# Moving the second-half output finishing of the previous expert within the Vector engine's expert loop

A Trainium2 kernel in raw Bass, reviewed for correctness before it was run.

## The reference

~~~python
import numpy as np
import jax
import jax.numpy as jnp
def _softmax(x, axis=-1):
    return jax.nn.softmax(x, axis=axis)
def _gelu(x):
    return jax.nn.gelu(x, approximate=True)
def _silu(x):
    return jax.nn.silu(x)
def _sigmoid(x):
    return jax.nn.sigmoid(x)
def _layernorm(x, axis=-1, eps=1e-05):
    m = jnp.mean(x, axis=axis, keepdims=True)
    v = jnp.var(x, axis=axis, keepdims=True)
    return (x - m) / jnp.sqrt(v + eps)
def _scatter_add(tgt, idx, src, axis=0):
    return tgt.at[idx].add(src)
def _segment_sum(src, seg, n):
    return jax.ops.segment_sum(src, seg, n)
kernel_name = 'mk_gnn_ffn_d1_gnn_r8_915514'
def setup_inputs(seed: int=0):
    np.random.seed(seed)
    _w = jnp.asarray
    def _rec_inputs():
        import jax
        import jax.numpy as jnp
        _gk = jax.random.key(seed)
        x = -0.0002117 + 1 * jax.random.normal(jax.random.fold_in(_gk, 1), (6250, 256), jnp.float32)
        _s = jax.random.randint(jax.random.fold_in(_gk, 2), (50000,), 0, 6250, jnp.int32)
        _d = jax.random.randint(jax.random.fold_in(_gk, 3), (50000,), 0, 6250, jnp.int32)
        _loop = jnp.arange(6250, dtype=jnp.int32)
        src = jnp.concatenate([_s, _d, _loop])
        dst = jnp.concatenate([_d, _s, _loop])
        _o = jnp.argsort(dst, stable=True)
        src = src[_o]
        dst = dst[_o]
        return (x, src, dst)
    x, src, dst = _rec_inputs()
    def _L0_gnn_setup():
        import jax, jax.numpy as jnp
        import numpy as np
        N_NODES = 12500
        NUM_FEATS = 256
        DIM = 256
        N_EDGES = 40000
        BN_EPS = 1e-05
        key = jax.random.key(seed)
        ks = jax.random.split(key, 16)
        x = jax.random.normal(ks[0], (N_NODES, NUM_FEATS), dtype=jnp.float32)
        edge_index = jax.random.randint(ks[1], (2, N_EDGES), 0, N_NODES, dtype=jnp.int64)
        s = 0.02
        inp = {'x': x, 'edge_index': edge_index}
        inp['W1a'] = jax.random.normal(ks[2], (NUM_FEATS, DIM), dtype=jnp.float32) * s
        inp['b1a'] = jnp.zeros((DIM,), jnp.float32)
        inp['W1b'] = jax.random.normal(ks[3], (DIM, DIM), dtype=jnp.float32) * s
        inp['b1b'] = jnp.zeros((DIM,), jnp.float32)
        inp['g1'] = jnp.ones((DIM,), jnp.float32)
        inp['be1'] = jnp.zeros((DIM,), jnp.float32)
        inp['W2a'] = jax.random.normal(ks[4], (DIM, DIM), dtype=jnp.float32) * s
        inp['b2a'] = jnp.zeros((DIM,), jnp.float32)
        inp['W2b'] = jax.random.normal(ks[5], (DIM, DIM), dtype=jnp.float32) * s
        inp['b2b'] = jnp.zeros((DIM,), jnp.float32)
        inp['g2'] = jnp.ones((DIM,), jnp.float32)
        inp['be2'] = jnp.zeros((DIM,), jnp.float32)
        inp['W3a'] = jax.random.normal(ks[6], (DIM, DIM), dtype=jnp.float32) * s
        inp['b3a'] = jnp.zeros((DIM,), jnp.float32)
        inp['W3b'] = jax.random.normal(ks[7], (DIM, DIM), dtype=jnp.float32) * s
        inp['b3b'] = jnp.zeros((DIM,), jnp.float32)
        inp['g3'] = jnp.ones((DIM,), jnp.float32)
        inp['be3'] = jnp.zeros((DIM,), jnp.float32)
        return inp
    _L0_gnn_all = _L0_gnn_setup()
    _L0_gnn_in = {k: v for k, v in _L0_gnn_all.items() if k in ('W1a', 'b1a', 'W1b', 'b1b', 'g1', 'be1', 'W2a', 'b2a', 'W2b', 'b2b', 'g2', 'be2', 'W3a', 'b3a', 'W3b', 'b3b', 'g3', 'be3')}
    del _L0_gnn_all
    def _L0_ffn_setup():
        import math
        import jax, jax.numpy as jnp
        import numpy as np
        CAPACITY_FACTOR = 1.25
        key = jax.random.key(seed)
        ks = jax.random.split(key, 5)
        B, L, D, F, E = (8, 1024, 256, 1024, 8)
        h = jax.random.normal(ks[0], (B, L, D), dtype=jnp.float32)
        gate_w = jax.random.normal(ks[1], (D, E), dtype=jnp.float32) * 0.02
        gate_b = jnp.zeros((E,), dtype=jnp.float32)
        w1 = jax.random.normal(ks[2], (E, D, F), dtype=jnp.float32) * (1.0 / math.sqrt(D))
        b1 = jnp.zeros((E, F), dtype=jnp.float32)
        w2 = jax.random.normal(ks[3], (E, F, D), dtype=jnp.float32) * (1.0 / math.sqrt(F))
        b2 = jnp.zeros((E, D), dtype=jnp.float32)
        return {'h': h, 'gate_w': gate_w, 'gate_b': gate_b, 'w1': w1, 'b1': b1, 'w2': w2, 'b2': b2}
    _L0_ffn_all = _L0_ffn_setup()
    _L0_ffn_in = {k: v for k, v in _L0_ffn_all.items() if k in ('gate_w', 'gate_b', 'w1', 'b1', 'w2', 'b2')}
    del _L0_ffn_all
    return {'x': x, 'src': src, 'dst': dst, 'L0_gnn_W1a': _L0_gnn_in['W1a'], 'L0_gnn_b1a': _L0_gnn_in['b1a'], 'L0_gnn_W1b': _L0_gnn_in['W1b'], 'L0_gnn_b1b': _L0_gnn_in['b1b'], 'L0_gnn_g1': _L0_gnn_in['g1'], 'L0_gnn_be1': _L0_gnn_in['be1'], 'L0_gnn_W2a': _L0_gnn_in['W2a'], 'L0_gnn_b2a': _L0_gnn_in['b2a'], 'L0_gnn_W2b': _L0_gnn_in['W2b'], 'L0_gnn_b2b': _L0_gnn_in['b2b'], 'L0_gnn_g2': _L0_gnn_in['g2'], 'L0_gnn_be2': _L0_gnn_in['be2'], 'L0_gnn_W3a': _L0_gnn_in['W3a'], 'L0_gnn_b3a': _L0_gnn_in['b3a'], 'L0_gnn_W3b': _L0_gnn_in['W3b'], 'L0_gnn_b3b': _L0_gnn_in['b3b'], 'L0_gnn_g3': _L0_gnn_in['g3'], 'L0_gnn_be3': _L0_gnn_in['be3'], 'L0_ffn_gate_w': _L0_ffn_in['gate_w'], 'L0_ffn_gate_b': _L0_ffn_in['gate_b'], 'L0_ffn_w1': _L0_ffn_in['w1'], 'L0_ffn_b1': _L0_ffn_in['b1'], 'L0_ffn_w2': _L0_ffn_in['w2'], 'L0_ffn_b2': _L0_ffn_in['b2']}
def reference(x, src, dst, L0_gnn_W1a, L0_gnn_b1a, L0_gnn_W1b, L0_gnn_b1b, L0_gnn_g1, L0_gnn_be1, L0_gnn_W2a, L0_gnn_b2a, L0_gnn_W2b, L0_gnn_b2b, L0_gnn_g2, L0_gnn_be2, L0_gnn_W3a, L0_gnn_b3a, L0_gnn_W3b, L0_gnn_b3b, L0_gnn_g3, L0_gnn_be3, L0_ffn_gate_w, L0_ffn_gate_b, L0_ffn_w1, L0_ffn_b1, L0_ffn_w2, L0_ffn_b2):
    import jax
    import jax.numpy as jnp
    def _L0_gnn_ref(x, edge_index, W1a, b1a, W1b, b1b, g1, be1, W2a, b2a, W2b, b2b, g2, be2, W3a, b3a, W3b, b3b, g3, be3):
        import jax, jax.numpy as jnp
        import numpy as np
        N_NODES = 12500
        NUM_FEATS = 256
        DIM = 256
        N_EDGES = 40000
        BN_EPS = 1e-05
        src, dst = (edge_index[0], edge_index[1])
        n = x.shape[0]
        def gin(h, Wa, ba, Wb, bb):
            agg = h + jax.ops.segment_sum(h[src], dst, num_segments=n)
            hid = jax.nn.relu(agg @ Wa + ba)
            return hid @ Wb + bb
        def bn(h, g, b):
            mu = h.mean(axis=0)
            var = h.var(axis=0)
            return (h - mu) * jax.lax.rsqrt(var + BN_EPS) * g + b
        h = bn(jax.nn.relu(gin(x, W1a, b1a, W1b, b1b)), g1, be1)
        h = bn(jax.nn.relu(gin(h, W2a, b2a, W2b, b2b)), g2, be2)
        h = bn(jax.nn.relu(gin(h, W3a, b3a, W3b, b3b)), g3, be3)
        return h
    def _L0_ffn_ref(h, gate_w, gate_b, w1, b1, w2, b2):
        import math
        import jax, jax.numpy as jnp
        import numpy as np
        CAPACITY_FACTOR = 1.25
        B, L, D = h.shape
        E = gate_w.shape[1]
        T = B * L
        C = max(1, math.ceil(CAPACITY_FACTOR * T / E))
        x = h.reshape(T, D)
        logits = x @ gate_w + gate_b
        probs = jax.nn.softmax(logits, axis=-1)
        idx = jnp.argmax(probs, axis=-1)
        prb = jnp.take_along_axis(probs, idx[:, None], axis=1)[:, 0]
        one_hot = jax.nn.one_hot(idx, E, dtype=jnp.float32)
        pos = (jnp.cumsum(one_hot, axis=0) * one_hot).sum(-1).astype(jnp.int32) - 1
        kept = pos < C
        pos_safe = jnp.where(kept, pos, C)
        buf = jnp.zeros((E, C, D), dtype=h.dtype).at[idx, pos_safe].set(x, mode='drop')
        hmid = jax.nn.relu(jnp.einsum('ecd,edf->ecf', buf, w1) + b1[:, None, :])
        ybuf = jnp.einsum('ecf,efd->ecd', hmid, w2) + b2[:, None, :]
        pos_g = jnp.minimum(pos, C - 1)
        y_tok = ybuf[idx, pos_g] * (prb * kept)[:, None]
        y = y_tok.reshape(B, L, D)
        y = jnp.nan_to_num(y, nan=0.0, posinf=10000.0, neginf=-10000.0)
        return y
    edge_index = jnp.stack([src, dst])
    x = x + _L0_gnn_ref(_layernorm(x, axis=-1), edge_index, L0_gnn_W1a, L0_gnn_b1a, L0_gnn_W1b, L0_gnn_b1b, L0_gnn_g1, L0_gnn_be1, L0_gnn_W2a, L0_gnn_b2a, L0_gnn_W2b, L0_gnn_b2b, L0_gnn_g2, L0_gnn_be2, L0_gnn_W3a, L0_gnn_b3a, L0_gnn_W3b, L0_gnn_b3b, L0_gnn_g3, L0_gnn_be3)
    x = x + _L0_ffn_ref(_layernorm(x, axis=-1)[None], L0_ffn_gate_w, L0_ffn_gate_b, L0_ffn_w1, L0_ffn_b1, L0_ffn_w2, L0_ffn_b2)[0]
    return x
_drawn_inputs = setup_inputs
def setup_inputs(seed=0):
    import zlib
    import numpy as np
    out = dict(_drawn_inputs(seed))
    spreads = {'L0_gnn_b1a': (0.0, 0.1),
     'L0_gnn_b1b': (0.0, 0.1),
     'L0_gnn_g1': (1.0, 0.2),
     'L0_gnn_be1': (0.0, 0.1),
     'L0_gnn_b2a': (0.0, 0.1),
     'L0_gnn_b2b': (0.0, 0.1),
     'L0_gnn_g2': (1.0, 0.2),
     'L0_gnn_be2': (0.0, 0.1),
     'L0_gnn_b3a': (0.0, 0.1),
     'L0_gnn_b3b': (0.0, 0.1),
     'L0_gnn_g3': (1.0, 0.2),
     'L0_gnn_be3': (0.0, 0.1),
     'L0_ffn_gate_b': (0.0, 0.1),
     'L0_ffn_b1': (0.0, 0.8),
     'L0_ffn_b2': (0.0, 0.631)}
    factors = {}
    for name, (base, spread) in spreads.items():
        noise = np.random.default_rng([zlib.crc32(name.encode()), seed]).standard_normal(out[name].shape)
        drawn = base * np.exp(spread * noise) if base else spread * noise
        out[name] = jnp.asarray(drawn.astype(out[name].dtype))
    for name, factor in factors.items():
        out[name] = (out[name] * factor).astype(out[name].dtype)
    return out
~~~

## The kernel before

This version passed the check below.

Parts that the change does not touch are left out, as marked.

~~~python
from contextlib import ExitStack
import numpy as np
import concourse.bass as bass
from concourse import mybir
F32 = mybir.dt.float32
F32R = mybir.dt.float32r
I32 = mybir.dt.int32
ALU = mybir.AluOpType
ACT = mybir.ActivationFunctionType
AX = mybir.AxisListType
P = 128
N = 6250
D = 256
HALVES = D // P
E_GNN = 106250
LAYERS = 3
EPS = 1e-5
TILES = -(-N // P)
NPAD = TILES * P
TAIL = N - (TILES - 1) * P
BATCH = 7
BATCHES = TILES // BATCH
SPLIT = BATCHES - 2
ROUTED = ((0, SPLIT * BATCH), (SPLIT * BATCH, TILES))
PAIRS = (BATCH + 1) // 2
CHUNKS = 4
GE = CHUNKS * P
GROUPS = -(-E_GNN // GE)
HALF_GROUPS = 4
SLOTS = HALF_GROUPS * CHUNKS
LOOPS = GROUPS // (2 * HALF_GROUPS)
HID_AT, OUT_AT, TURN_AT, KEEP_AT, ROWS_AT = 1, 3, 5, 4, 6
GROWS = GROUPS // 2
LAST_E = E_GNN - (GROUPS - 1) * GE
NODES_B = 2 * P
LAG = 3
FRONT = LAG * NODES_B
BLOCKS = LOOPS + 2
COLS = FRONT + NPAD + P
ARENA = TILES * (D + 2)
EXPERTS = 8
FF = 1024
FC = FF // P
CAP = -(-5 * N // (4 * EXPERTS))
CT = -(-CAP // P)
CAPP = CT * P
HALF_T = -(-CT // 2)
LAST_M = -(-(CAP - (CT - 1) * P) // 32) * 32
HALF_COLS = (HALF_T * P, (CT - HALF_T - 1) * P + LAST_M)
FINISH_AT = (1, 4)
W_AT = 1
RPAIRS = CT // 2
ROW = D + 2
NO_SLOT = EXPERTS * CAPP
NEG_INF = float("-inf")
SLOW_STEPS = 2 + TILES * 6
assert TILES % BATCH == 0 and GROUPS % (2 * HALF_GROUPS) == 0
assert FRONT + N == (BLOCKS - 1) * NODES_B + TAIL
assert 0 < LAST_E < GE and GROWS <= P and CT % 4 == 0 and HALF_T * P <= 512
def gnn_moe_program(nc, t, out):
    with ExitStack() as ctx:
        def sb(name, shape, dt=F32):
            return ctx.enter_context(nc.sbuf_tensor(name, shape, dt))
        def sem(name):
            return ctx.enter_context(nc.semaphore(name))
        h_dram = [nc.dram_tensor(f"h_dram{i}", (FRONT + NPAD, D), F32, kind="Internal").ap() for i in range(LAYERS)]
        dispatch_dram = nc.dram_tensor("dispatch_dram", (EXPERTS * CAPP, ROW), F32, kind="Internal").ap()
        x_dram = nc.dram_tensor("x_dram", (NPAD, D), F32, kind="Internal").ap()
        at_agg = -(-nc.sbuf_base // 32) * 32
        agg = sb("agg", [P, HALVES, COLS])
        at_x = -(-nc.sbuf_base // 32) * 32
        x_flat = sb("x_flat", [P, TILES * D])
        x_sb = x_flat[:, 0:TILES * D].rearrange("p (t d) -> p t d", d=D)
        at_arena = -(-nc.sbuf_base // 32) * 32
        arena = sb("arena", [P, ARENA])
        tokens = arena[:, 0:TILES * ROW].rearrange("p (t d) -> p t d", d=ROW)
        at = 0
        def carve(words):
            nonlocal at
            at += words
            assert at <= ARENA
            return arena[:, at - words:at]
        rows = carve(SLOTS * (D + 1)).rearrange("p (s d) -> p s d", d=D + 1)
        onehot = carve(2 * GE).rearrange("p (b c n) -> p b c n", b=2, c=CHUNKS)
        prep0 = at
        def carve_prep(dt=F32):
            return carve(2 * GE).bitcast(dt).rearrange("p (q e) -> p q e", q=2)
        src_i, dst_i = carve_prep(I32), carve_prep(I32)
        src_f, dst_f, key_f, rel_f = (carve_prep() for _ in range(4))
        deg_row = arena[0:1, prep0:prep0 + COLS]
        idx_cols = sb("idx_cols", [P, GROUPS * CHUNKS + SLOTS], I32)
        rel_cols = sb("rel_cols", [P, (GROUPS + 1) * CHUNKS])
        dst_cols = sb("dst_cols", [P, GROUPS * CHUNKS])
        idx_now = sb("idx_now", [P, 2, SLOTS], I32)
        base = sb("base", [P, 2])
        any_far = sb("any_far", [P, 1])
        base_row = sb("base_row", [1, GROUPS], I32)
        least_i = sb("least_i", [1, GROUPS], I32)
        late_row = sb("late_row", [1, 3, GROUPS])
        general_f = sb("general_f", [1, 3])
        general_flag = sb("general_flag", [1, 1], I32)
        c_row = sb("c_row", [1, D])
        slow_idx = sb("slow_idx", [P, 1], I32)
        slow_rel = sb("slow_rel", [P, 1])
        ident = sb("ident", [P, P])
        ones = sb("ones", [P, P])
        upto = sb("upto", [P, P])
        blank = sb("blank", [P, ROW])
        iota_i = agg[:, 0, FRONT:FRONT + P].bitcast(I32)
        iota = sb("iota", [P, P])
        eps_col = sb("eps_col", [P, 1])
        w_gnn = sb("w_gnn", [P, LAYERS, 2, HALVES, D])
        gate_w = sb("gate_w", [P, HALVES, EXPERTS])
        gate_b = sb("gate_b", [P, EXPERTS])
        VEC0 = EXPERTS * FC
        PARAMS = 1 + LAYERS * 6 + 2
        CONSTS = 14
        NVEC = VEC0 + LAYERS * 4 * HALVES
        vec_rows = arena[0:NVEC, ARENA - P:]
        assert prep0 + COLS <= ARENA - P and at <= ARENA - P
        vecs = sb("vecs", [P, NVEC])
        partial = sb("partial", [P, 2, D + 1])
# ... lines 123 to 125 left out
        u_stage = fm[:, 2:4].rearrange("p a m b -> p (a m b)").rearrange("p (m n) -> p m n", m=HALVES)
        assert BATCH >= 7
        short = [fm[:, 4], fm[:, 5]]
        bn_st = sb("bn_st", [P, HALVES, BLOCKS, 6])
# ... lines 130 to 133 left out
        TE = TILES * EXPERTS
# ... lines 135 to 143 left out
        W = HALVES * FF
        HM = 2 * FC * HALF_T * P
# ... lines 146 to 151 left out
        bufT_parts = as_parts("bufT_parts", [P, 2, HALVES, CAPP], at_agg + 4 * at_bufT)
        hmid_parts = [as_parts(f"hmid_parts{n}", [P, 2, FC, HALF_T * P], at) for n, at in enumerate((at_x, at_arena))]
        y_out = agg_flat[:, at_y:at_y + CT * D].rearrange("p (c d) -> p c d", c=CT)
        hmid = [flat[:, 0:HM].rearrange("p (o f n) -> p o f n", o=2, f=FC) for flat in (x_flat, arena)]
# ... lines 156 to 159 left out
        finite = fm[:, 0:2].rearrange("p a m b -> p (a m b)").bitcast(I32)
        assert W == FC * D
        def pair_tiles(p):
            return range(2 * p, min(2 * p + 2, BATCH))
        def tok_slot(p, n):
            q = p % 3
            assert FRONT >= 6 * P
            at = agg[:, q, 0:4 * P].rearrange("p (c w) -> p c w", w=D) if q < 2 else agg[:, :, 4 * P:6 * P]
            return at[:, 0:n, :]
        def pair_before(i, p):
            return PAIRS * i + (PAIRS if p == 0 else PAIRS + 1 if p == 3 else p + 1)
        nm_flat = nm[:, :, :].rearrange("p a b -> p (a b)")
        fm_flat = fm[:, :, :, :].rearrange("p a m b -> p (a m b)")
        def route_place(part, k):
            lo, hi = ROUTED[part]
            n = (hi - lo) * EXPERTS
            if part == 0:
                assert 7 * EXPERTS <= P
                return agg[:, 0, FRONT + k * n:FRONT + (k + 1) * n]
            return (nm_flat, fm_flat)[k // 4][:, k % 4 * n:(k % 4 + 1) * n]
        bank = [ctx.enter_context(nc.psum_tensor(f"bank{i}", [P, 512], F32)) for i in range(8)]
# ... lines 181 to 199 left out
        X_TILES = (range(0, 4), range(4, BATCH))
# ... lines 201 to 249 left out
        y_weighted = sem("y_weighted")
        fix = sem("fix")
        y_done = sem("y_done")
        y_cleared = sem("y_cleared")
        x_saved = sem("x_saved")
# ... lines 255 to 260 left out
        def has_second(eng, e):
            return eng.value_load(second[0:1, e:e + 1] if isinstance(e, int) else second[0:1, bass.ds(e, 1)],
                                  min_val=0, max_val=1)
        def skip(eng, semaphore, done, steps):
            eng.wait_ge(semaphore, done)
            eng.sem_inc(semaphore, steps)
        H2 = CT - HALF_T
        def queue_no(i, s):
            return (i, 1) if s == 0 else (i + 1, 0)
# ... lines 270 to 285 left out
        def _(sp):
            sp.wait_ge(cleared, 2)
            for flat, dst in ((t["dst"], dst_i), (t["src"], src_i)):
                sp.dma_start(dst[0:GROWS, 0, :],
                             flat[0:GROWS * GE].rearrange("(p e) -> p e", e=GE)).then_inc(edges_in, 16)
                sp.dma_start(dst[0:GROWS - 1, 1, :],
                             flat[GROWS * GE:(GROUPS - 1) * GE].rearrange("(p e) -> p e", e=GE)).then_inc(edges_in, 16)
                sp.dma_start(dst[GROWS - 1:GROWS, 1, 0:LAST_E],
                             flat[(GROUPS - 1) * GE:E_GNN].rearrange("(p e) -> p e", p=1)).then_inc(edges_in, 16)
            sp.wait_ge(cleared, 3)
            for i in range(BATCHES):
# ... lines 297 to 339 left out
            def load_weights(w, e):
                src = t["L0_ffn_w1" if w == 0 else "L0_ffn_w2"]
                src = src[bass.ds(e, 1)] if not isinstance(e, int) else src[e:e + 1]
                c = HALVES if w == 0 else FC
                sp.dma_start(w_exp[:, w, 1, :].rearrange("p (c n) -> p c n", c=c),
                             src.rearrange("o (c p) n -> (o p) c n", p=P)).then_inc(w_in[w], 16)
            def load_b2(e, s):
                src = t["L0_ffn_b2"][bass.ds(e, 1), :] if not isinstance(e, int) else t["L0_ffn_b2"][e:e + 1, :]
                sp.dma_start(b2_rows[:, s], src.rearrange("o d -> (o d)").partition_broadcast(P)).then_inc(b2_in[s], 16)
            def load_buf(e, s):
# ... lines 350 to 361 left out
            load_b2(1, 1)
            def load_next(i, s, more):
                e = 2 * i + s
                if more:
                    gate(sp, bufT_turned, (e + 1) * CT)
                    gate(sp, numbered, 2 * (e + 1))
# ... lines 368 to 371 left out
                load_weights(1, e + 1)
                if more:
                    sp.wait_ge(y_added, (e + 1) * CT + 2)
                    load_b2(e + 2, s)
# ... lines 376 to 382 left out
        def _(pool):
# ... lines 384 to 450 left out
            def serve(i, s):
                e = 2 * i + s
                gate(pool, numbered, 2 * (e + 1))
                for c in range(CT):
                    if not (isinstance(e, int) and e == 0):
                        gate(pool, result_out[c], 16 * e)
                    pool.indirect_dma_start(
                        xrows[:, c, :], None, x_dram,
                        bass.IndirectOffsetOnAxis(ap=numbers[:, s, c:c + 1], axis=0)).then_inc(xrow_in[c], 16)
                for c in range(CT):
                    if c % 2 == 0:
                        gate(pool, y_done, e * RPAIRS + c // 2 + 1)
                    if c >= HALF_T:
                        gate(pool, xrow_in[c], 16 * (e + 1))
                    pool.indirect_dma_start(
# ... lines 466 to 473 left out
        def _(act):
# ... lines 475 to 485 left out
            act.dma_start(gate_b[:, :], t["L0_ffn_gate_b"].partition_broadcast(P)).then_inc(params_in, 16)
            act.sem_inc(x_in_agg[1], len(X_TILES[1]))
            act.sem_inc(partial_copied, 2)
            act.sem_inc(hid_ready, 1)
# ... lines 490 to 510 left out
            for layer in range(LAYERS):
                width = D + 1 if layer == 0 else D
                def mlp_hid(b, size, is_short=False):
                    to, _, _, banks = places(is_short)
                    if not is_short:
                        gate(act, out_summed, b + 1)
                    gate(act, hid_summed, b + 1)
# ... lines 518 to 521 left out
                def mlp_u(b, size, is_short=False):
                    _, to, _, banks = places(is_short)
                    if not is_short:
                        gate(act, u_kept, b + 1)
                        if layer < LAYERS - 1:
# ... lines 527 to 596 left out
            def weigh(s, e, c):
                gate(act, y_added, e * CT + c + 1 + 2)
                nc.scalar.activation(y_out[:, c, :], y_out[:, c, :], ACT.Copy, scale=weights[:, s, c:c + 1]).then_inc(y_weighted, 1)
            def expert(i, s, last=False):
                e = 2 * i + s
                def hidden(n):
                    if not (isinstance(e, int) and e == 0):
                        gate(act, y_summed, e * CT)
                    cols = HALF_COLS[n]
                    for f in range(FC):
                        q = n * FC + f
                        gate(act, f_summed, e * 2 * FC + q + 1)
                        bias = vecs[:, bass.ds(e * FC + f, 1)] if not isinstance(e, int) else vecs[:, e * FC + f:e * FC + f + 1]
                        nc.scalar.activation(hmid_parts[n][:, 0, f, 0:cols], bank[q % 4][:, 0:cols], ACT.Relu, bias=bias)
                        nc.scalar.activation(hmid[n][:, 1, f, 0:cols], bank[q % 4][:, 0:cols], ACT.Relu, bias=bias).then_inc(f_read, 1)
                more = has_second(act, e)
                hidden(0)
                hi_weights(1, e)
                with act.If(more > 0):
                    hidden(1)
                with act.Else():
                    skip(act, f_read, e * 2 * FC + FC + 4, FC)
                act.end_ifs()
                for c in range(HALF_T):
                    weigh(s, e, c)
                    if c == W_AT and not last:
                        hi_weights(0, e + 1)
                with act.If(more > 0):
                    for c in range(HALF_T, CT):
                        weigh(s, e, c)
                with act.Else():
                    skip(act, y_weighted, e * CT + HALF_T, H2)
                act.end_ifs()
            act.wait_ge(routed, 2)
# ... lines 631 to 638 left out
        def _(pe):
# ... lines 640 to 647 left out
            for a, src in enumerate((src_f, rel_f, dst_f)):
                for q in range(2):
                    for c in range(CHUNKS):
                        ins = pe.transpose(bank[2 * a + q][:, c * GROWS:(c + 1) * GROWS],
                                           src[0:GROWS, q, c * P:(c + 1) * P], ident[0:GROWS, 0:GROWS])
                    ins.then_inc(prep_turned, 1)
            for n, col in enumerate((base[0:GROWS, 0:1], base[0:GROWS, 1:2], any_far[0:GROWS, :])):
                ins = pe.transpose(bank[6][0:1, n * GROWS:(n + 1) * GROWS], col, ident[0:GROWS, 0:GROWS])
            ins.then_inc(prep_turned, 1)
            pe.wait_ge(tables_ready, 2)
# ... lines 658 to 661 left out
            with pe.Fori(0, BATCHES) as i:
                for j in range(BATCH):
                    which = 0 if j in X_TILES[0] else 1
                    pe.wait_ge(x_in_agg[which], i * len(X_TILES[which]) + X_TILES[which].index(j) + 1)
                    pe.sem_inc(gate_passed, 1)
                    pe.wait_ge(x_normed, i * BATCH + j + 1)
                    turn_tile(lambda m: nm[:, j, m * P:(m + 1) * P], j, x_turned)
            for which, tiles in enumerate(X_TILES):
                pe.wait_ge(x_in_agg[which], (BATCHES + 1) * len(tiles))
            pe.wait_ge(params_in, 16 * PARAMS)
            pe.transpose(bank[7][:, 0:NVEC], vec_rows[:, :], ident[0:NVEC, 0:NVEC]).then_inc(vecs_turned, 1)
            pe.wait_ge(vecs_ready, 1)
            general = pe.value_load(general_flag[0:1, 0:1], min_val=0, max_val=1)
            for layer in range(LAYERS):
# ... lines 676 to 687 left out
                def mlp_first(idx, size, is_short=False):
                    b = layer * BLOCKS + idx
                    bank_1 = places(is_short)[3][0]
                    if not is_short:
                        pe.wait_ge(hid_ready, b + 1)
                    for m in range(HALVES):
                        to = bank_1[:, m * NODES_B:m * NODES_B + size]
                        for k in range(HALVES):
                            ins = pe.matmul(to, wgt(layer, 0, k, m), agg[:, k, bass.ds(idx * NODES_B, size)],
                                            start=(k == 0), stop=(layer == 0 and k == HALVES - 1))
                        if layer > 0:
                            ins = pe.matmul(to, c_row[0:1, m * P:(m + 1) * P], deg_row[0:1, bass.ds(idx * NODES_B, size)],
                                            start=False, stop=True)
                    ins.then_inc(hid_summed, 1)
                def mlp_second(idx, size, is_short=False):
                    b = layer * BLOCKS + idx
                    from_hid, _, _, banks = places(is_short)
                    gate(pe, hid_ready, b + 2)
                    if not is_short:
                        gate(pe, u_ready, b + 1)
                    for m in range(HALVES):
# ... lines 709 to 712 left out
                def mlp_turn(idx, size, is_short=False):
                    b = layer * BLOCKS + idx
                    _, from_u, _, banks = places(is_short)
                    if layer < LAYERS - 1:
                        gate(pe, u_ready, b + 2)
                        if not is_short:
                            gate(pe, u_read, b + 1)
                        for c in range(size // P):
# ... lines 721 to 788 left out
            def score(i, meanwhile=None):
                def scores(p):
# ... lines 791 to 793 left out
                    for n, j in enumerate(tiles):
                        for m in range(HALVES):
                            ins = pe.matmul(bank[7][:, bass.ds((i * BATCH + j) * EXPERTS, EXPERTS)],
                                            tok_slot(p, len(tiles))[:, n, m * P:(m + 1) * P], gate_w[:, m, :],
                                            start=(m == 0), stop=(m == HALVES - 1))
                    ins.then_inc(tok_scored, 1)
# ... lines 800 to 806 left out
                turn_tokens(PAIRS - 1)
                if meanwhile is not None:
                    h_turn(meanwhile)
                for p in range(1, PAIRS):
# ... lines 811 to 826 left out
            def turn_buf(i, s, c):
# ... lines 828 to 830 left out
                ins.then_inc(bufT_turned, 1)
            def expert(i, s, last=False):
                e = 2 * i + s
                def first_layer(n):
                    cols = HALF_COLS[n]
                    gate(pe, bufT_copied, e * CT + (CT if n else HALF_T) + 2)
                    for f in range(FC):
                        q = n * FC + f
                        gate(pe, f_read, e * 2 * FC + q + 1)
                        for k in range(HALVES):
                            for a, b in ((0, 0), (0, 1), (1, 0)):
                                ins = pe.matmul(bank[q % 4][:, 0:cols],
                                                w_parts[:, 0, a, k * FF + f * P:k * FF + (f + 1) * P],
                                                bufT_parts[:, b, k, n * HALF_T * P:n * HALF_T * P + cols],
                                                start=(k == 0 and a + b == 0), stop=(k == HALVES - 1 and a == 1))
                        ins.then_inc(f_summed, 1)
                def second_layer(c):
                    n, at = c // HALF_T, c % HALF_T * P
                    if at == 0:
                        gate(pe, f_split, e * 2 * FC + (n + 1) * FC)
                    m = LAST_M if c == CT - 1 else P
                    gate(pe, y_added, e * CT + c + 1)
                    for f in range(FC):
                        for a, b in ((0, 0), (0, 1), (1, 0)):
                            ins = pe.matmul(bank[4 + c % 2][0:m, 0:D], hmid_parts[n][:, a, f, at:at + m],
                                            w_parts[:, 1, b, f * D:(f + 1) * D],
                                            start=(f == 0 and a + b == 0), stop=(f == FC - 1 and a == 1))
                    ins.then_inc(y_summed, 1)
                gate(pe, w_lo[0], e + 1)
                more = has_second(pe, e)
                first_layer(0)
                with pe.If(more > 0):
                    first_layer(1)
                with pe.Else():
                    gate(pe, bufT_copied, (e + 1) * CT + 2)
                    skip(pe, f_summed, e * 2 * FC + FC, FC)
                pe.end_ifs()
                gate(pe, w_lo[1], e + 1)
                if not last:
                    ni, ns = queue_no(i, s)
                    gate(pe, buf_in[ns], 16 * (ni + 1))
                for c in range(HALF_T):
                    if not last:
                        turn_buf(ni, ns, c)
                    second_layer(c)
                with pe.If(more > 0):
                    for c in range(HALF_T, CT):
                        if not last:
                            turn_buf(ni, ns, c)
                        second_layer(c)
                with pe.Else():
                    if not last:
                        for c in range(HALF_T, CT):
                            turn_buf(ni, ns, c)
                    skip(pe, y_summed, e * CT + HALF_T, H2)
                pe.end_ifs()
            pe.wait_ge(buf_in[0], 16)
# ... lines 888 to 895 left out
        def _(dve):
# ... lines 897 to 904 left out
            dve.sem_inc(u_read, 1)
            dve.sem_inc(x_in_agg[0], len(X_TILES[0]))
            dve.sem_inc(tok_copied, PAIRS)
            dve.sem_inc(h_read, PAIRS)
            dve.sem_inc(bufT_copied, 2)
            dve.sem_inc(y_added, 2)
            G = slice(0, GROWS)
# ... lines 912 to 924 left out
            for a, cols in enumerate((idx_cols, rel_cols, dst_cols)):
                for q in range(2):
                    dve.wait_ge(prep_turned, 2 * a + q + 1)
                    to = cols[:, 0:GROUPS * CHUNKS].rearrange("p (g c) -> p c g", c=CHUNKS)[:, :, q * GROWS:(q + 1) * GROWS]
                    turned_edges = bank[2 * a + q][:, 0:CHUNKS * GROWS].rearrange("p (c g) -> p c g", c=CHUNKS)
                    link(dve.tensor_scalar(to, turned_edges, float(FRONT if a == 0 else 0), None, ALU.add))
            link(dve.tensor_copy(rel_cols[:, GROUPS * CHUNKS:], rel_cols[:, 0:CHUNKS]))
# ... lines 932 to 936 left out
            link(dve.tensor_reduce(general_f[:, 0:1], late_row[:, 2, :], AX.X, ALU.max))
            link(dve.tensor_reduce(general_f[:, 1:2], bank[6][0:1, GROUPS:GROUPS + GROWS], AX.X, ALU.max))
            link(dve.tensor_tensor(general_f[:, 2:3], general_f[:, 0:1], general_f[:, 1:2], ALU.max))
            dve.tensor_copy(general_flag[:, :], general_f[:, 2:3]).then_inc(tables_ready, 1)
            dve.wait_ge(tables_ready, 2)
            LN_STEPS = BATCH + 6
# ... lines 943 to 975 left out
            for which, tiles in enumerate(X_TILES):
                dve.wait_ge(x_in_agg[which], (BATCHES + 1) * len(tiles))
            general = dve.value_load(general_flag[0:1, 0:1], min_val=0, max_val=1)
            for j in range(3):
                dve.wait_ge(stored[j], 16 * BATCHES)
            for layer in range(LAYERS):
                def add_window(first, par, done):
                    if layer == 0:
                        counts = deg_row[0:1, bass.ds(first, P)]
                        dve.tensor_tensor(counts, counts, bank[2 + par][0:1, D:D + P], ALU.add)
                    window = agg[:, :, bass.ds(first, P)]
                    dve.tensor_tensor(window, window, bank[2 + par][:, 0:D].rearrange("p (m n) -> p m n", m=HALVES),
                                      ALU.add).then_inc(done, 1)
# ... lines 989 to 993 left out
                def add_sums(g, gl, par):
                    first = dve.value_load(base_row[0:1, bass.ds(gl, 1)], min_val=0, max_val=N - 1)
                    gate(dve, added, g + 2)
                    gate(dve, sums_turned, g + 1 + 2)
                    add_window(FRONT + first, par, added)
                def mlp_keep(idx, size, real, is_short=False):
                    b = layer * BLOCKS + idx
# ... lines 1001 to 1073 left out
            def add_h(i):
                for p in range(PAIRS):
                    n = len(pair_tiles(p))
                    x_pair = x_sb[:, bass.ds(i * BATCH + 2 * p, n), :].rearrange("p a d -> p (a d)")
                    gate(dve, h_turned, i * PAIRS + p + 1)
# ... lines 1079 to 1083 left out
            def copy_tokens(i):
                for p in range(PAIRS):
                    n = len(pair_tiles(p))
                    gate(dve, tok_turned, i * PAIRS + p + 1 + PAIRS)
                    gate(dve, tok_scored, pair_before(i, p))
# ... lines 1089 to 1092 left out
            def route_part(part):
# ... lines 1094 to 1129 left out
                else:
                    link(dve.tensor_tensor(second_f[:, :], r_a[0:1, n - EXPERTS:n], queued[0:1, :], ALU.add))
                    link(dve.tensor_scalar(second_f[:, :], second_f[:, :], float(HALF_T * P), None, ALU.is_gt))
                    link(dve.tensor_copy(second[:, :], second_f[:, :]))
                    link(dve.tensor_tensor(by_tile(r_a), by_tile(r_a), queued[:, :].unsqueeze(1).to_broadcast([P, hi - lo, EXPERTS]), ALU.add))
                link(dve.tensor_tensor(r_a, r_a, r_f, ALU.subtract))
                link(dve.tensor_tensor(r_a, r_a, bank[4][:, 0:n], ALU.add))
                link(dve.tensor_tensor(r_a, r_a, r_e, ALU.mult))
                link(dve.tensor_reduce(row(PLACE), by_tile(r_a), AX.X, ALU.add))
                link(dve.tensor_scalar(row(KEPT), row(PLACE), float(CAP), None, ALU.is_le))
                link(dve.tensor_tensor(row(SENT), row(KEPT), row(REAL), ALU.mult))
                link(dve.scalar_tensor_tensor(out=row(ROW_S), in0=row(CHOICE), scalar=float(CAPP), in1=row(PLACE), op0=ALU.mult, op1=ALU.add))
                link(dve.scalar_tensor_tensor(out=row(ROW_T), in0=row(ROW_S), scalar=-float(NO_SLOT + 1), in1=row(SENT), op0=ALU.add, op1=ALU.mult))
                link(dve.tensor_scalar(scatter_idx[:, lo:hi], row(ROW_T), float(NO_SLOT), None, ALU.add))
                link(dve.tensor_copy(tokens[:, lo:hi, D:D + 1].bitcast(I32), tok_i[:, lo:hi].unsqueeze(2)))
                dve.tensor_copy(tokens[:, lo:hi, D + 1:D + 2], row(PROB).unsqueeze(2)).then_inc(routed, 1)
            add_h(0)
            with dve.Fori(1, SPLIT + 1) as i:
                add_h(i)
                copy_tokens(i - 1)
            route_part(0)
            add_h(BATCHES - 1)
            copy_tokens(BATCHES - 2)
            copy_tokens(BATCHES - 1)
            route_part(1)
            def lo_weights(w, e):
                gate(dve, w_hi[w], e + 1)
                dve.tensor_tensor(w_parts[:, w, 1, :], w_exp[:, w, 1, :], w_parts[:, w, 0, :].bitcast(F32), ALU.subtract).then_inc(w_lo[w], 1)
            def split_buf(i, s, c):
                t_no = (2 * i + s) * CT + c + 1
                turned_tile = bank[6 + c % 2][:, 0:D].rearrange("p (k n) -> p k n", k=HALVES)
                hi, lo = (bufT_parts[:, o, :, c * P:(c + 1) * P] for o in range(2))
                gate(dve, bufT_turned, t_no)
                dve.tensor_copy(hi, turned_tile).then_inc(bufT_hi, 1)
                gate(dve, bufT_hi, t_no)
                dve.tensor_tensor(lo, turned_tile, hi.bitcast(F32), ALU.subtract).then_inc(bufT_copied, 1)
            def finish_pair(i, s, r):
                e = 2 * i + s
                y2 = y_out[:, 2 * r:2 * r + 2, :].rearrange("p c d -> p (c d)")
                x2 = xrows[:, 2 * r:2 * r + 2, :].rearrange("p c d -> p (c d)")
                step = (e * RPAIRS + r) * 3
                gate(dve, y_weighted, e * CT + 2 * r + 2)
                if isinstance(e, int) and step == 0:
                    pass
                else:
                    gate(dve, y_done, e * RPAIRS + r)
                dve.tensor_scalar(finite, y2, 0.0, 0.0, ALU.mult, ALU.is_equal)
                dve.tensor_scalar(safe, y2, 1e4, -1e4, ALU.min, ALU.max).then_inc(fix, 1)
                gate(dve, fix, step + 1)
                dve.scalar_tensor_tensor(out=safe, in0=y2, scalar=NEG_INF, in1=safe, op0=ALU.is_ge, op1=ALU.mult).then_inc(fix, 1)
                gate(dve, fix, step + 2)
                dve.copy_predicated(safe, finite, y2).then_inc(fix, 1)
                gate(dve, fix, step + 3)
                for c in (2 * r, 2 * r + 1):
                    gate(dve, xrow_in[c], 16 * (e + 1))
                dve.tensor_tensor(x2, x2, safe, ALU.add).then_inc(y_done, 1)
            def finish_second(i, s, more):
                e = 2 * i + s
                with dve.If(more > 0):
                    for r in range(HALF_T // 2, RPAIRS):
                        finish_pair(i, s, r)
                with dve.Else():
                    skip(dve, fix, 3 * (e * RPAIRS + HALF_T // 2), 3 * (H2 // 2))
                    skip(dve, y_done, e * RPAIRS + HALF_T // 2, H2 // 2)
                dve.end_ifs()
            def expert(i, s, first=False, last=False):
                e = 2 * i + s
                pi, ps = (i, 0) if s == 1 else (i - 1, 1)
                ni, ns = queue_no(i, s)
                def split_hidden(n, f):
                    cols = HALF_COLS[n]
                    gate(dve, f_read, e * 2 * FC + n * FC + f + 1 + 4)
                    dve.tensor_tensor(hmid_parts[n][:, 1, f, 0:cols], hmid[n][:, 1, f, 0:cols],
                                      hmid_parts[n][:, 0, f, 0:cols].bitcast(F32), ALU.subtract).then_inc(f_split, 1)
                def add_bias(c):
                    gate(dve, y_summed, e * CT + c + 1)
                    if not first and c % 2 == 0:
                        gate(dve, y_done, (e - 1) * RPAIRS + c // 2 + 1)
                    m = LAST_M if c == CT - 1 else P
                    dve.tensor_tensor(y_out[0:m, c, :], bank[4 + c % 2][0:m, 0:D], b2_rows[0:m, s], ALU.add).then_inc(y_added, 1)
                if not first:
                    more_before = has_second(dve, 2 * pi + ps)
                for f in range(FC):
                    split_hidden(0, f)
                    if f == FINISH_AT[0] and not first:
                        for r in range(1, HALF_T // 2):
                            finish_pair(pi, ps, r)
                    if f == FINISH_AT[1] and not first:
                        finish_second(pi, ps, more_before)
                lo_weights(1, e)
                more = has_second(dve, e)
                with dve.If(more > 0):
                    for f in range(FC):
                        split_hidden(1, f)
                with dve.Else():
                    skip(dve, f_split, e * 2 * FC + FC, FC)
                dve.end_ifs()
                gate(dve, b2_in[s], 16 * (i + 1))
                if not last:
                    take_numbers(ni, ns)
                for c in range(HALF_T):
                    if not last:
                        split_buf(ni, ns, c)
                    add_bias(c)
                    if c == W_AT + 1 and not last:
                        lo_weights(0, e + 1)
                if last:
                    for r in range(HALF_T // 2):
                        finish_pair(i, s, r)
                with dve.If(more > 0):
                    for c in range(HALF_T, CT):
                        if not last:
                            split_buf(ni, ns, c)
                        add_bias(c)
                with dve.Else():
                    if not last:
                        for c in range(HALF_T, CT):
                            split_buf(ni, ns, c)
                    skip(dve, y_added, e * CT + HALF_T + 2, H2)
                dve.end_ifs()
                if last:
                    finish_second(i, s, more)
                else:
                    finish_pair(i, s, 0)
            def take_numbers(i, s):
                e = 2 * i + s
                gate(dve, buf_in[s], 16 * (i + 1))
                if not (isinstance(e, int) and e < 2):
                    for c in range(CT):
                        gate(dve, result_out[c], 16 * (e - 1))
                dve.tensor_copy(numbers[:, s, :], buf[:, s, :, D:D + 1].bitcast(I32).rearrange("p c o -> p (c o)")).then_inc(numbered, 1)
                dve.tensor_copy(weights[:, s, :], buf[:, s, :, D + 1:D + 2].rearrange("p c o -> p (c o)")).then_inc(numbered, 1)
            lo_weights(0, 0)
            dve.wait_ge(y_cleared, 1)
            take_numbers(0, 0)
            for c in range(CT):
                split_buf(0, 0, c)
            expert(0, 0, first=True)
            expert(0, 1)
            with dve.Fori(1, EXPERTS // 2 - 1) as i:
                for s in range(2):
                    expert(i, s)
            expert(EXPERTS // 2 - 1, 0)
            expert(EXPERTS // 2 - 1, 1, last=True)
_INS = ["x", "src", "dst"] + [f"L0_gnn_{n}" for l in (1, 2, 3) for n in
                              (f"W{l}a", f"b{l}a", f"W{l}b", f"b{l}b", f"g{l}", f"be{l}")] + \
       [f"L0_ffn_{n}" for n in ("gate_w", "gate_b", "w1", "b1", "w2", "b2")]
def kernel(**inputs):
    import numpy as _np
    import concourse.bacc as _bacc
    from concourse import mybir as _mybir
    from concourse.bass_utils import run_bass_kernel_spmd as _run
    nc = _bacc.Bacc("TRN2", target_bir_lowering=False, num_devices=1)
    arrays, args = {}, {}
    for name in _INS:
        a = _np.ascontiguousarray(inputs[name])
        arrays[f"in_{name}_dram"] = a
        args[name] = nc.dram_tensor(f"in_{name}_dram", a.shape, _mybir.dt.from_np(a.dtype), kind="ExternalInput").ap()
    out = nc.dram_tensor("out_dram", (N, D), _mybir.dt.float32, kind="ExternalOutput").ap()
    gnn_moe_program(nc, args, out)
    r = _run(nc, [arrays], core_ids=[0])
    return r.results[0]["out_dram"]
~~~

## The change

The Vector engine finishes the previous expert's second four output tiles (clean-up, residual add, handover to the scatter) in pairs. The change moves this work out of the first hidden-split loop, which feeds the tensor engine at the start of an expert. Pairs 2 and 3 are now finished one at a time among the second-half hidden splits. When the current expert has no second half, they are finished in its Else branch, and the last expert keeps the old placement. `finish_second` gains a `pairs` argument so that its skip counts match the pairs it covers, and the shape assertion is tightened to `CT == 8`.

~~~diff
--- before.py
+++ after.py
@@ -55,9 +55,9 @@
 NEG_INF = float("-inf")
 SLOW_STEPS = 2 + TILES * 6
 assert TILES % BATCH == 0 and GROUPS % (2 * HALF_GROUPS) == 0
 assert FRONT + N == (BLOCKS - 1) * NODES_B + TAIL
-assert 0 < LAST_E < GE and GROWS <= P and CT % 4 == 0 and HALF_T * P <= 512
+assert 0 < LAST_E < GE and GROWS <= P and CT == 8 and HALF_T * P <= 512
 def gnn_moe_program(nc, t, out):
     with ExitStack() as ctx:
         def sb(name, shape, dt=F32):
             return ctx.enter_context(nc.sbuf_tensor(name, shape, dt))
@@ -1182,16 +1182,16 @@
                 gate(dve, fix, step + 3)
                 for c in (2 * r, 2 * r + 1):
                     gate(dve, xrow_in[c], 16 * (e + 1))
                 dve.tensor_tensor(x2, x2, safe, ALU.add).then_inc(y_done, 1)
-            def finish_second(i, s, more):
+            def finish_second(i, s, more, pairs=range(HALF_T // 2, RPAIRS)):
                 e = 2 * i + s
                 with dve.If(more > 0):
-                    for r in range(HALF_T // 2, RPAIRS):
+                    for r in pairs:
                         finish_pair(i, s, r)
                 with dve.Else():
-                    skip(dve, fix, 3 * (e * RPAIRS + HALF_T // 2), 3 * (H2 // 2))
-                    skip(dve, y_done, e * RPAIRS + HALF_T // 2, H2 // 2)
+                    skip(dve, fix, 3 * (e * RPAIRS + pairs[0]), 3 * len(pairs))
+                    skip(dve, y_done, e * RPAIRS + pairs[0], len(pairs))
                 dve.end_ifs()
             def expert(i, s, first=False, last=False):
                 e = 2 * i + s
                 pi, ps = (i, 0) if s == 1 else (i - 1, 1)
@@ -1213,15 +1213,18 @@
                     split_hidden(0, f)
                     if f == FINISH_AT[0] and not first:
                         for r in range(1, HALF_T // 2):
                             finish_pair(pi, ps, r)
-                    if f == FINISH_AT[1] and not first:
+                    if f == FINISH_AT[1] and last:
                         finish_second(pi, ps, more_before)
                 lo_weights(1, e)
                 more = has_second(dve, e)
                 with dve.If(more > 0):
                     for f in range(FC):
                         split_hidden(1, f)
+                        if f in FINISH_AT and not first and not last:
+                            at = HALF_T // 2 + FINISH_AT.index(f)
+                            finish_second(pi, ps, more_before, range(at, at + 1))
                 with dve.Else():
                     skip(dve, f_split, e * 2 * FC + FC, FC)
                 dve.end_ifs()
                 gate(dve, b2_in[s], 16 * (i + 1))
@@ -1245,8 +1248,10 @@
                     if not last:
                         for c in range(HALF_T, CT):
                             split_buf(ni, ns, c)
                     skip(dve, y_added, e * CT + HALF_T + 2, H2)
+                    if not first and not last:
+                        finish_second(pi, ps, more_before)
                 dve.end_ifs()
                 if last:
                     finish_second(i, s, more)
                 else:
~~~

## The check

The check is the build for the chip, then a run in the instruction-level simulator with its race detector on. The run must end, and the outputs must be finite and agree with the reference within bounds. The ways it can end:

A. it passes
B. a data race: two accesses to the same memory (SBUF, PSUM or DRAM) that nothing orders, a PSUM bank conflict among them
C. a semaphore race: a wait that different increments can meet, or an increment or clear that is not ordered with a wait and can change what the wait sees
D. deadlock or hang: instructions wait on each other for ever, whether the build finds the cycle, the simulator stops, or the run times out
E. NaN or inf turns up in an output or on the way
F. wrong values: finite, but they differ from the reference by more than the check allows
G. a read of memory that was never written or still holds another tile's data, or an access out of bounds
H. the build refuses the kernel: no space, an operand or instruction that the hardware rules do not allow, or a check of the builder such as low-precision accumulation
I. the chip stops the program with an error

## The review, before the run

**Numbers.** CAP = 977, CT = 8, HALF_T = 4, H2 = 4, RPAIRS = 4, FC = 8 and FINISH_AT = (1, 4). The second half therefore covers tiles 4–7, which are pairs 2 and 3. `CT == 8` holds.

**Counts in `finish_second`.** For one pair, Else waits for `fix` at 3·(4e+r) and adds 3, then waits for `y_done` at 4e+r and adds 1. `finish_pair` adds the same amounts. With the default range the sums are 6 and 2, as before. Pair 1 still comes first, at f = 1 of the first loop, so the order is 0, 1, 2, 3. Safe.

**Current expert has a second half.** Pairs 2 and 3 of expert e−1 finish after splits 1 and 4 of the second loop. `add_bias(4)` and `add_bias(6)` need `y_done` at 4(e−1)+3 and 4(e−1)+4, and both are reached earlier in DVE order. `y_weighted` for e−1 comes from ACT's previous expert body. Later ACT and PE work does not wait on `y_done`, so there is no cycle here.

**Buffers.** `safe` and `finite` are used by DVE only and remain chained through `fix` and `y_done`. Tiles 4–7 of `y_out` are rewritten only after `add_bias` passes its `y_done` gate. The gather of `xrows` for e waits for `result_out[c]` at 16e. Delaying the finish opens no race.

**Registers and nesting.** `more_before` now lives alongside `more`, and one If sits inside another. That looks legal, although the visible code shows no other nested use of `end_ifs`. The local `at` in `expert` shadows nothing that its helper functions use.

**Current expert has no second half (least trust).** The DVE order for 1 ≤ e ≤ 6 is:
1. the first split loop, which finishes only pair 1 of e−1;
2. Else: `skip(dve, f_split, ...)`, with no finishing;
3. `take_numbers(ni, ns)`, for expert e+1;
4. the first four `split_buf`/`add_bias` steps;
5. the second Else, where `finish_second(pi, ps, more_before)` now stands.

Step 3 contains `gate(dve, result_out[c], 16 * (e - 1))` for all eight c. Its local e is the next expert, so the threshold is 16·e for the current e. That means every output DMA of expert e−1 must have landed, tiles 4–7 included.

Pool issues those in `serve(e−1)` behind `gate(pool, y_done, e * RPAIRS + c // 2 + 1)`. Tile 4 needs `y_done` ≥ 4(e−1)+3. At step 3 the count is 4(e−1)+2, from pairs 0 and 1. The missing increments come only from step 5, later on the same engine. DVE waits for Pool and Pool waits for DVE.

It makes no difference whether e−1 had a second half: its skip increments sit in the same late call. For e = 1, `take_numbers` handles expert 2, which is not exempted by `e < 2`, so the threshold is 16 and tiles 4–7 of expert 0 are required.

The old code finished both pairs at f = 4 of the first loop, before `take_numbers`. The gate is also needed: `numbers[:, s, :]` for e+1 reuses the slot that e−1's scatter reads.

**Is that branch taken?** `second` is set when an expert's queue exceeds 512, while the mean is 6250/8 ≈ 781. A router logit has a standard deviation near 0.02·16 = 0.32, and `gate_b` shifts each expert by about 0.1, roughly 0.3 standard deviations. This spreads the loads by something like 45% in log terms, and 512 is only 34% below the mean. Each expert has perhaps a one-in-four chance of being at or below 512, so at least one of experts 1–6 is very likely there. If all six exceeded 512, the run would pass.

**Numerics.** The arithmetic is unchanged; only its position moved. No new uninitialised read appears.

Chances: A 13%, B 2%, C 2%, D 78%, E 0.5%, F 1%, G 0.5%, H 2.5%, I 0.5%.

Forecast: D

## The result

The version deadlocked.

~~~text
DeadlockException: Deadlock detected!
simulate(): machine quiescent with 5 timeline(s) still parked — deadlock:
  core 0 I-10149: parked on SemWait { wait: SyncWait { sync_type: semaphore, id: 225, ant_name: Some("result_out4"), wait_mode: sem_ge_reg, wait_value: None, wait_reg: Some("DVE_tmp_10138") }, receive_overhead_ns: 11 }
  core 0 I-1413: parked on SemWait { wait: SyncWait { sync_type: semaphore, id: 209, ant_name: Some("y_done"), wait_mode: sem_ge_reg, wait_value: None, wait_reg: Some("Pool_tmp_1410") }, receive_overhead_ns: 8 }
  core 0 I-2857: parked on SemWait { wait: SyncWait { sync_type: semaphore, id: 206, ant_name: Some("y_added"), wait_mode: sem_ge_reg, wait_value: None, wait_reg: Some("Activation_tmp_2739") }, receive_overhead_ns: 4 }
  core 0 I-428: parked on SemWait { wait: SyncWait { sync_type: semaphore, id: 205, ant_name: Some("y_summed"), wait_mode: sem_ge_reg, wait_value: None, wait_reg: Some("SP_tmp_402") }, receive_overhead_ns: 0 }
  core 0 I-5506: parked on SemWait { wait: SyncWait { sync_type: semaphore, id: 200, ant_name: Some("bufT_copied"), wait_mode: sem_ge_reg, wait_value: None, wait_reg: Some("PE_tmp_5503") }, receive_overhead_ns: 12 }
  Core 0: DVE waits for PL, PL waits for DVE.
  The program has branches, so an instruction said to be still to come may never run.
  Core 0: DVE is stuck at I-10149 (EventSemaphore): result_out4 (Sem225) is 32 and must be >= 48. PL I-1420 (DMACopy, kernel.py:465) would add 16, but comes 4 instructions after I-1413, where PL is stuck; 1 more instruction would add to it.
  Core 0: PL is stuck at I-1413 (EventSemaphore, just after kernel.py:465): y_done (Sem209) is 10 and must be >= 11. DVE I-9411 (TensorTensor, kernel.py:1185) adds 1 on each pass of its loop, and DVE is stuck in that loop at I-10149; 35 more instructions would add to it.
  Core 0: ACT is stuck at I-2857 (EventSemaphore, just before kernel.py:599): y_added (Sem206) is 26 and must be >= 27. DVE I-9644 (TensorTensor, kernel.py:1209) adds 1 on each pass of its loop, and DVE is stuck in that loop at I-10149; 35 more instructions would add to it.
  Core 0: PE is stuck at I-5506 (EventSemaphore, just before kernel.py:830): bufT_copied (Sem200) is 34 and must be >= 35. DVE I-9629 (TensorTensor, kernel.py:1165) adds 1 on each pass of its loop, and DVE is stuck in that loop at I-10149; 35 more instructions would add to it.
[cut]
~~~

## The repair

A later version passed the same check. Against the failing version:

~~~diff
--- before.py
+++ after.py
@@ -1205,37 +1205,37 @@
                     gate(dve, y_summed, e * CT + c + 1)
                     if not first and c % 2 == 0:
                         gate(dve, y_done, (e - 1) * RPAIRS + c // 2 + 1)
                     m = LAST_M if c == CT - 1 else P
                     dve.tensor_tensor(y_out[0:m, c, :], bank[4 + c % 2][0:m, 0:D], b2_rows[0:m, s], ALU.add).then_inc(y_added, 1)
                 if not first:
                     more_before = has_second(dve, 2 * pi + ps)
                 for f in range(FC):
                     split_hidden(0, f)
+                    if f == 3:
+                        take_numbers(i, s)
                     if f == FINISH_AT[0] and not first:
                         for r in range(1, HALF_T // 2):
                             finish_pair(pi, ps, r)
                     if f == FINISH_AT[1] and last:
                         finish_second(pi, ps, more_before)
                 lo_weights(1, e)
                 more = has_second(dve, e)
                 with dve.If(more > 0):
                     for f in range(FC):
                         split_hidden(1, f)
                         if f in FINISH_AT and not first and not last:
                             at = HALF_T // 2 + FINISH_AT.index(f)
                             finish_second(pi, ps, more_before, range(at, at + 1))
                 with dve.Else():
                     skip(dve, f_split, e * 2 * FC + FC, FC)
                 dve.end_ifs()
                 gate(dve, b2_in[s], 16 * (i + 1))
-                if not last:
-                    take_numbers(ni, ns)
                 for c in range(HALF_T):
                     if not last:
                         split_buf(ni, ns, c)
                     add_bias(c)
                     if c == W_AT + 1 and not last:
                         lo_weights(0, e + 1)
                 if last:
                     for r in range(HALF_T // 2):
                         finish_pair(i, s, r)
@@ -1260,19 +1260,18 @@
                 e = 2 * i + s
                 gate(dve, buf_in[s], 16 * (i + 1))
                 if not (isinstance(e, int) and e < 2):
                     for c in range(CT):
                         gate(dve, result_out[c], 16 * (e - 1))
                 dve.tensor_copy(numbers[:, s, :], buf[:, s, :, D:D + 1].bitcast(I32).rearrange("p c o -> p (c o)")).then_inc(numbered, 1)
                 dve.tensor_copy(weights[:, s, :], buf[:, s, :, D + 1:D + 2].rearrange("p c o -> p (c o)")).then_inc(numbered, 1)
             lo_weights(0, 0)
             dve.wait_ge(y_cleared, 1)
-            take_numbers(0, 0)
             for c in range(CT):
                 split_buf(0, 0, c)
             expert(0, 0, first=True)
             expert(0, 1)
             with dve.Fori(1, EXPERTS // 2 - 1) as i:
                 for s in range(2):
                     expert(i, s)
             expert(EXPERTS // 2 - 1, 0)
             expert(EXPERTS // 2 - 1, 1, last=True)
~~~

## Which parts matter

Each of these was run through the same check:

- only the part of the repair at lines 1214 to 1214 (from `if f == FINISH_AT[0] and not first:`) of the failing version: failed with a data race ("RaceCondition: Single-core race (core 0) / READ(x_flat) without proper synchronization with prior op WRITE(x_flat) that updates buf_in0 to 32, but this READ only waited on buf_in0 >= 16. The prior op is SDMA packets on HWDGE queue of SP (qSPDynamicHW) engines 0,1,2,3,4,5,6,7,8,9,10,11,12,13,14,15 (#198 on engine 0). / Prior Instruction I-383 :  SP DMACopy out=[dt.float32@x_flat_set+8192:[[12544, 128], [258, 8], [1, 258]], R64[SP_bcreg0_lo:SP_bcreg0_hi]] in=[dt.float32@dispatch_dram_set:R[SP_tmp_381][[258, 128], [33024, 8], [1, 258]], R64[SP_bcreg0_lo:SP_")
- only the part of the repair at lines 1231 to 1232 (from `if not last:`) of the failing version: read memory that it had not written, or went out of bounds ("RuntimeError: Attempt to read data for sbuf tensor weights (id: 49) accessed memory that's uninitialized")
- only the part of the repair at lines 1269 to 1269 (from `take_numbers(0, 0)`) of the failing version: read memory that it had not written, or went out of bounds ("RuntimeError: Attempt to read data for sbuf tensor weights (id: 49) accessed memory that's uninitialized")
- the repair without its part at lines 1214 to 1214 (from `if f == FINISH_AT[0] and not first:`) of the failing version: read memory that it had not written, or went out of bounds ("RuntimeError: Attempt to read data for sbuf tensor weights (id: 49) accessed memory that's uninitialized")
- the repair without its part at lines 1231 to 1232 (from `if not last:`) of the failing version: failed with a data race ("RaceCondition: Single-core race (core 0) / READ(x_flat) without proper synchronization with prior op WRITE(x_flat) that updates buf_in1 to 32, but this READ only waited on buf_in1 >= 16. The prior op is SDMA packets on HWDGE queue of SP (qSPDynamicHW) engines 0,1,2,3,4,5,6,7,8,9,10,11,12,13,14,15 (#202 on engine 0). / Prior Instruction I-418 :  SP DMACopy out=[dt.float32@x_flat_set+10256:[[12544, 128], [258, 8], [1, 258]], R64[SP_bcreg0_lo:SP_bcreg0_hi]] in=[dt.float32@dispatch_dram_set:R[SP_tmp_416][[258, 128], [33024, 8], [1, 258]], R64[SP_bcreg0_lo:SP")
- the repair without its part at lines 1269 to 1269 (from `take_numbers(0, 0)`) of the failing version: failed with a data race ("RaceCondition: Single-core race (core 0) / READ(x_flat) without proper synchronization with prior op WRITE(x_flat) that updates buf_in0 to 32, but this READ only waited on buf_in0 >= 16. The prior op is SDMA packets on HWDGE queue of SP (qSPDynamicHW) engines 0,1,2,3,4,5,6,7,8,9,10,11,12,13,14,15 (#198 on engine 0). / Prior Instruction I-383 :  SP DMACopy out=[dt.float32@x_flat_set+8192:[[12544, 128], [258, 8], [1, 258]], R64[SP_bcreg0_lo:SP_bcreg0_hi]] in=[dt.float32@dispatch_dram_set:R[SP_tmp_381][[258, 128], [33024, 8], [1, 258]], R64[SP_bcreg0_lo:SP_")

## Why

**The lines.** The change narrowed the old early finish to `if f == FINISH_AT[1] and last:`. For experts 1 to 6 that have no second half, it put `finish_second(pi, ps, more_before)` into the second Else of `expert`. In that body, `take_numbers(ni, ns)` stands before the second Else. It contains, for all eight c, `gate(dve, result_out[c], 16 * (e - 1))`, where e is the next expert. So the current expert waits there for the output DMAs of the expert before it.

**Code order.**
- On DVE, the gate in `take_numbers(ni, ns)` comes first. The calls that finish or skip pairs 2 and 3 of the previous expert come after it.
- On Pool, `gate(pool, y_done, e * RPAIRS + c // 2 + 1)` comes first. The DMA that raises `result_out[c]` comes after it; the tool places I-1420 four instructions after I-1413.

Each engine's wait therefore stands ahead of the increment the other needs.

**The numbers.**
1. DVE needs `result_out4` ≥ 48, so 16·(e−1) = 48 and the next expert is 4. The caller is expert 3, which is i = 1, s = 1, the first trip of `dve.Fori(1, EXPERTS // 2 - 1)`. The value 32 covers experts 0 and 1, so expert 2's tile 4 is missing.
2. Pool needs `y_done` ≥ 11 = 2·4 + 4 // 2 + 1, which is expert 2, c = 4. The value 10 = 2·4 + 2 means only pairs 0 and 1 of expert 2 are done.
3. Had expert 3 taken its second split loop, `y_done` would be 12 at this point. It therefore took the first Else, which only skips `f_split`.

Experts 1 and 2 got past the same gate, so they must have had second halves; without one, the same wait would have stopped them.

ACT, waiting for `y_added` 27 = 3·8 + 0 + 1 + 2, is a follower. PE's wait also depends on the stuck DVE, for `bufT_copied`. SP is parked on `y_summed`; the tool's account of that wait is not printed.

**The repair.** It removes the call for the next expert and puts `take_numbers(i, s)` at `f == 3` of the expert's own first split loop. It also removes the initial `take_numbers(0, 0)`, since expert 0 now makes its own call. The gate now asks for expert e−2's outputs. Pairs 2 and 3 of e−2 were finished in expert e−1's body, in whichever branch it took, so Pool can issue them without further help from DVE. The ordering wait stays and the late finishing stays, so this is a cure and not a silencing.

**The parts.** All three hunks are needed, because each expert must call `take_numbers` exactly once.
- Where calls are missing, `weights` is read before it is written. This happened with only 1231–1232, with only 1269, and with the repair lacking 1214.
- Where an expert is taken twice, there is a race on `x_flat`. This happened with only 1214, with the repair lacking 1231–1232, and with the repair lacking 1269. The likely cause is that the first call's two increments of `numbered` already let SP pass `gate(sp, numbered, 2 * (e + 1))` and reload `buf`, and nothing orders that reload with the second call's read.

These six runs stopped on other faults, so none isolates the deadlock. Only the whole repair is shown to pass.

A smaller alternative would finish pairs 2 and 3 in the first Else, beside the `f_split` skip and ahead of `take_numbers`. Not run.

The evidence does not print the queue lengths. That expert 3 held at most 512 tokens follows from `y_done` and the test against `HALF_T * P`.

## On a chip

It would hang a chip too: the two waits are real semaphore waits in two engine programs, and no timing can satisfy either once an expert from 1 to 6 has no second half. This rests on the code and on the Trainium skill's "Debugging Trainium Hangs", which lists unsatisfiable semaphore waits among the usual causes of a kernel hang. No chip run is shown.

## The review in hindsight

The review was right, and in detail. The deciding step was to write out the DVE order for an expert without a second half and to evaluate the gate inside `take_numbers` with the callee's e rather than the caller's: "Its local e is the next expert, so the threshold is 16·e for the current e."

With e = 3 its formulas give the tool's figures: 48 wanted on `result_out4`, `y_done` at 4(e−1)+2 = 10, and Pool wanting 4(e−1)+3 = 11. It also saw that the skip increments of a previous expert without a second half sit in the same late call.

The one soft place was whether the branch is taken at all, since that depends on data. It estimated the load spread from the router weights and bias and said that the run would pass if all six experts exceeded 512 tokens. That fits what happened: experts 1 and 2 got through and expert 3 did not.

## What to carry to other kernels

When an increment is moved later in one engine's program, list every wait that engine now meets before it, including waits inside helper functions, and evaluate each with the index the helper is called with. Follow each such wait to the engine that satisfies it, and check that this engine does not need a postponed increment, either itself or through another engine it waits for. Do this for each side of every runtime branch, since here only the path without a second half closed the cycle. When a call that increments a semaphore is moved, move every copy of it: the part runs failed when an expert's call was missing and when it was made twice.
